# A change to a kernel

A Trainium2 kernel in raw Bass. Each change is traced through the code before it is run; then its result is given, and at the end why.

## The inputs

From the reference program:

~~~python
kernel_name = 'mk_prb_d1_jaxref_r4_87a0d9'
~~~

The reference program's inputs, by name, type and shape:

~~~text
L0_attn_x: float32 [2, 2048, 256]
L0_attn_Wq: float32 [256, 256]
L0_attn_bq: float32 [256]
L0_attn_Wk: float32 [256, 256]
L0_attn_bk: float32 [256]
L0_attn_Wv: float32 [256, 256]
L0_attn_bv: float32 [256]
L0_attn_Wo: float32 [256, 256]
L0_attn_bo: float32 [256]
L0_attn_relative_k: float32 [511, 16]
L0_attn_relative_v: float32 [511, 16]
L0_ffn_router_w: float32 [8, 256]
L0_ffn_gate_w: float32 [8, 256, 512]
L0_ffn_gate_b: float32 [8, 512]
L0_ffn_up_w: float32 [8, 256, 512]
L0_ffn_up_b: float32 [8, 512]
L0_ffn_down_w: float32 [8, 512, 256]
L0_ffn_down_b: float32 [8, 256]
~~~

## The kernel

This version passes the check below. Parts that the changes do not touch are left out, as marked.

~~~python
# ... lines 1 to 8 stand in the diff
P = 128
B, L, D, H, DK = 2, 2048, 256, 16, 16
MAXLEN = 256
TOK = B * L
BH = B * H
NB = L // P
KD = D // P
CH = 512
NCH = TOK // CH
TPC = CH // P
NE, F = 8, 512
FT = F // P
EPS = 1e-5
PARTS = 6 * DK
Q_PLANES = (0, 0, 1, 1, 0, 2)
K_PLANES = (0, 1, 0, 1, 2, 0)
M_LO, M_HI = -6, 2
WIN = (M_HI - M_LO + 1) * P
RELW = WIN + P
REL0 = P * M_LO - (P - 1)
def window(c):
    return max(M_LO, -c), min(M_HI, NB - 1 - c)
def blocks(c):
    lo, hi = window(c)
    return hi - lo + 1
def rel_groups(c):
    return -(-(blocks(c) + 1) // 4)
GROUPS_BH = sum(rel_groups(c) for c in range(NB))
GROUPS_BEFORE = [sum(rel_groups(i) for i in range(c)) for c in range(NB)]
PGROUPS = NB // 4
# ... lines 39 to 45 stand in the diff
def t_group_index(it, k):
    return it * (2 * TGROUPS_BH) + t_group_static(k)
def t_group_static(k):
    c = k % NB
    return (k // NB) * TGROUPS_BH + PGROUPS * c + GROUPS_BEFORE[c]
def evac_plan(c):
    rel = rel_groups(c)
    plan = ["act", "dve", "act", "dve"]
    plan += ["dve"] + ["act"] * (rel - 2) + ["dve"] * (rel > 1)
    return plan
# ... lines 56 to 66 left out
def group_blocks(c, g):
    if g < PGROUPS:
        return range(4 * g, 4 * g + 4)
    n = 4 * (g - PGROUPS)
    return range(n, min(n + 4, blocks(c) + 1))
def segments(c):
    lo, hi = window(c)
    edges = [(0, (c + lo) * P, 1), ((c + lo) * P, (c + hi + 1) * P, 0), ((c + hi + 1) * P, L, 2)]
    out = []
    for bank in range(L // CH):
        for a, z, kind in edges:
# ... lines 78 to 81 left out
def project(nc, hbm, keep):
    with ExitStack() as ctx:
        def sb(name, shape, dt=FP32):
            return ctx.enter_context(nc.sbuf_tensor(name, shape, dt))
        def sem(name):
            return ctx.enter_context(nc.semaphore(name))
# ... lines 88 to 110 left out
        psum = [ctx.enter_context(nc.psum_tensor(f"pa{i}", [P, CH], FP32)) for i in range(8)]
# ... lines 112 to 128 left out
        s_hi = sem("a_high")
# ... lines 130 to 135 left out
        s_id = sem("a_constants")
        s_pre = sem("a_memset")
# ... lines 138 to 142 left out
        def _(sp):
            for t, src in ((wq, hbm["wqT"]), (wk, hbm["wkT"]), (wv, hbm["wvT"]), (wr, hbm["router_wT"])):
                sp.dma_start(t[:, :, :], src.rearrange("(k p) n -> p k n", p=P)).then_inc(s_w, 16)
            for t, src in ((bq, hbm["bq"]), (bk, hbm["bk"])):
                sp.dma_start(t[:, :], src).then_inc(s_w, 16)
            sp.dma_start(rel_ends[:, :], hbm["rel_k_ends"]).then_inc(s_w, 16)
            sp.dma_start(bv[:, :], hbm["bv"].to_broadcast([P, D])).then_inc(s_w, 16)
            sp.dma_start(keep["rv"][:, :, :], hbm["rel_v"].rearrange("(n p) d -> p n d", p=P)).then_inc(s_w, 16)
            sp.dma_start(keep["rv_lo"][:, :], hbm["rel_v"][0:1, :].to_broadcast([P, DK])).then_inc(s_w, 16)
            sp.dma_start(keep["rv_hi"][:, :], hbm["rel_v"][RELW - 1:RELW, :].to_broadcast([P, DK])).then_inc(s_w, 16)
# ... lines 153 to 155 left out
            for s, plane in enumerate(K_PLANES):
                sp.dma_start(keep["rk_stack"][DK * s:DK * (s + 1), :], rk_parts[:, plane, :]).then_inc(s_rkd, 16)
            def pair(gg):
# ... lines 159 to 164 left out
                for par in range(2):
                    g = gg * 2 + par
                    sp.wait_ge(s_xc, g + 2)
                    sp.nop(nofuse=True)
                    sp.dma_start(hbm["xT"][:, :, bass.ds(g * CH, CH)], xc[par][:, :, :]).then_inc(s_xcw[par], 16)
                    for v, (kind, half) in enumerate(full_of):
                        sp.wait_ge(s_pl, g * NFULL + v + 3)
                        sp.nop(nofuse=True)
                        rows = hbm["planes"][kind, :, half * P:(half + 1) * P, bass.ds(g * CH, CH)]
# ... lines 174 to 179 left out
            sp.nop(nofuse=True)
            for i in range(2):
                sp.wait_ge(s_xcw[i], 16 * NCH // 2)
                sp.nop(nofuse=True)
                sp.wait_ge(s_plw[i], 16 * NCH * NFULL // 2)
                sp.nop(nofuse=True)
        @block.gpsimd
        def _(pool):
# ... lines 188 to 202 stand in the diff
                    pool.wait_ge(s_fr, i + 3)
                    pool.nop(nofuse=True)
                    nc.gpsimd.tensor_copy(planes[:, v % 2, 1, :], rest[:, v % 2, :]).then_inc(s_mid, 1)
                    pool.wait_ge(s_mid, i + 1)
                    nc.gpsimd.tensor_tensor(planes[:, v % 2, 2, :], rest[:, v % 2, :], planes[:, v % 2, 1, :],
                                            ALU.subtract).then_inc(s_pl, 1)
        @block.scalar
        def _(act):
            act.sem_inc(s_f, NFULL)
            act.wait_ge(s_kb, 4)
            with act.Fori(0, NCH // 2) as gg:
                for par in range(2):
                    g = gg * 2 + par
                    act.wait_ge(s_mo, g * TPC + TPC)
                    nc.scalar.activation(std[:, par, :], moments[:, par, :, 1], ACT.Sqrt,
                                         bias=eps[:, 0:1]).then_inc(s_std, 1)
                    for v, (kind, half) in enumerate(full_of):
                        act.wait_ge(s_qk, g * 4 + (half if kind == 0 else 2 + half) + 1)
                        act.wait_ge(s_fr, g * NFULL + v + 1)
                        bias, scale = (bq, 1.0) if kind == 0 else (kbias[:, kind - 1, :], DK ** -0.5)
                        nc.scalar.activation(full[:, v % 2, :], qk_ps[half][:, :], ACT.Identity,
                                             bias=bias[:, half:half + 1], scale=scale).then_inc(s_f, 1)
        @block.vector
        def _(dve):
# ... lines 227 to 232 left out
            nc.vector.tensor_scalar(kbias[:, 0, :], bk[:, :], DK ** -0.5, None, ALU.mult).then_inc(s_kb, 1)
            dve.wait_ge(s_kb, 2)
            for e in range(2):
                nc.vector.tensor_scalar(kbias[:, 1 + e, :], kbias[:, 0, :], rel_ends[:, e:e + 1], None,
                                        ALU.add).then_inc(s_kb, 1)
            dve.wait_ge(s_rk, 16)
            nc.vector.tensor_copy(rk_parts[:, 0, :], rk[:, :]).then_inc(s_rkp, 1)
            dve.wait_ge(s_rkp, 1)
            nc.vector.tensor_tensor(rk_rest[:, :], rk[:, :], rk_parts[:, 0, :], ALU.subtract).then_inc(s_rkp, 1)
            dve.wait_ge(s_rkp, 2)
            nc.vector.tensor_copy(rk_parts[:, 1, :], rk_rest[:, :]).then_inc(s_rkp, 1)
# ... lines 244 to 250 stand in the diff
                    dve.wait_ge(s_x[par], gg * 16 + 16)
                    for t in range(TPC):
                        nc.vector.bn_stats(stats[:, t, :], xin[:, par, t, :]).then_inc(s_st, 1)
                    dve.wait_ge(s_st, g * TPC + TPC)
                    dve.nop(nofuse=True)
                    for t in range(TPC):
# ... lines 257 to 260 left out
                    for t in range(TPC):
                        ins = nc.vector.tensor_scalar(xn[:, par, t, :], xin[:, par, t, :], moments[:, par, t, 0:1],
                                                      rstd[:, par, t:t + 1], ALU.subtract, ALU.mult)
                    ins.then_inc(s_xn, 1)
# ... lines 265 to 267 left out
                    for k in range(KD):
                        ins = nc.vector.tensor_copy(xc[par][:, k, :], xt_ps[k][:, :])
                    ins.then_inc(s_xc, 1)
                    for v in range(NFULL):
# ... lines 272 to 275 left out
                        nc.vector.tensor_copy(planes[:, v % 2, 0, :], full[:, v % 2, :]).then_inc(s_hi, 1)
                        dve.wait_ge(s_pl, i + 1)
                        dve.wait_ge(s_hi, i + 1)
                        nc.vector.tensor_tensor(rest[:, v % 2, :], full[:, v % 2, :], planes[:, v % 2, 0, :],
                                                ALU.subtract).then_inc(s_fr, 1)
                    for t in range(TPC):
# ... lines 282 to 288 stand in the diff
                            ins.then_inc(s_ve, 1)
                    dve.wait_ge(s_v, g * 3 + 3)
                    nc.vector.tensor_copy(keep["logits"][:, bass.ds(g * TPC, TPC), :],
                                          r_ps[:, 0:TPC * NE].rearrange("p (t e) -> p t e", t=TPC)).then_inc(s_ve, 1)
            pair(0, True)
            with dve.Fori(1, NCH // 2) as gg:
# ... lines 295 to 301 stand in the diff
                    g = gg * 2 + par
                    pe.wait_ge(s_xn, g + 3)
                    pe.wait_ge(s_xc, g + 1)
                    for k in range(KD):
                        for t in range(TPC):
                            ins = nc.tensor.transpose(xt_ps[k][:, t * P:(t + 1) * P],
                                                      xn[:, par, t, k * P:(k + 1) * P], keep["ident"][:, :])
                    ins.then_inc(s_xt, 1)
                    pe.wait_ge(s_xc, g + 2)
                    for w, half, read in ((wq, 0, 5), (wq, 1, 8), (wk, 0, NFULL + 1), (wk, 1, NFULL + 2)):
                        pe.wait_ge(s_f, g * NFULL + read)
                        for k in range(KD):
                            ins = nc.tensor.matmul(qk_ps[half][:, :], w[:, k, half * P:(half + 1) * P],
                                                   xc[par][:, k, :], start=(k == 0), stop=(k == KD - 1))
                        ins.then_inc(s_qk, 1)
                    for t in range(TPC):
                        if t % 2 == 0:
                            pe.wait_ge(s_ve, g * 3 + t // 2 + 1)
                        for k in range(KD):
                            ins = nc.tensor.matmul(v_ps[t // 2][:, (t % 2) * D:(t % 2 + 1) * D],
                                                   xc[par][:, k, t * P:(t + 1) * P], wv[:, k, :],
                                                   start=(k == 0), stop=(k == KD - 1))
                        if t % 2:
                            ins.then_inc(s_v, 1)
                    pe.wait_ge(s_ve, g * 3 + 3)
                    for t in range(TPC):
                        for k in range(KD):
                            ins = nc.tensor.matmul(r_ps[:, t * NE:(t + 1) * NE], xc[par][:, k, t * P:(t + 1) * P],
                                                   wr[:, k, :], start=(k == 0), stop=(k == KD - 1))
                    ins.then_inc(s_v, 1)
def attend(nc, hbm, keep):
    with ExitStack() as ctx:
        def sb(name, shape, dt=FP32):
            return ctx.enter_context(nc.sbuf_tensor(name, shape, dt))
# ... lines 336 to 359 stand in the diff
        s_g = sem("b_rel_product")
        s_ge = sem("b_rel_on_chip")
        s_gw = [sem(f"b_rel_stored{i}") for i in range(2)]
        s_gr = [sem(f"b_skewed{i}") for i in range(2)]
# ... lines 364 to 370 stand in the diff
        s_ev = {"act": sem("b_t_evac_act"), "dve": sem("b_t_evac_dve")}
        s_pv = sem("b_pt_used")
# ... lines 373 to 384 stand in the diff
            with eng.Fori(0, UNITS // STEP - 1) as it:
                for k in range(PEEL, PEEL + STEP):
                    step(it, k)
            for k in range(PEEL, STEP + LAG_O):
                step(UNITS // STEP - 1, k)
        def exists(it, k):
            return not isinstance(it, int) or 0 <= STEP * it + k < UNITS
        def uses(it, k, slots, inc=1):
            return it * (STEP // slots * inc) + (k // slots + 1) * inc
        def load_stacks(sp, it, head):
            b = head % 2
            for s in range(6):
                rows = bass.ds((it + head // 2) * DK, DK)
                sp.dma_start(q_stack[b][DK * s:DK * (s + 1), :],
                             hbm["planes"][0, Q_PLANES[s], rows, b * L:(b + 1) * L]).then_inc(s_stk[b], 16)
                sp.dma_start(k_stack[b][DK * s:DK * (s + 1), :, :],
                             hbm["planes"][1:4, K_PLANES[s], rows, b * L:(b + 1) * L].rearrange(
# ... lines 402 to 404 left out
        def _(sp):
            load_stacks(sp, 0, 0)
            def step(it, k):
                if k >= 1 and exists(it, k - 1):
                    u = k - 1
                    sp.wait_ge(s_gw[u % 2], uses(it, u, 2, 16))
                    sp.nop(nofuse=True)
                    if u >= 2:
                        sp.wait_ge(s_add, it * (4 * STEP) + 4 * (u - 1))
# ... lines 414 to 439 stand in the diff
                    if k >= 2:
                        sp.wait_ge(s_gr[k % 2], uses(it, k - 2, 2, 16))
                        sp.nop(nofuse=True)
                    w = (blocks(k % NB) + 1) * P
                    sp.dma_start(hbm["rel_scratch"][k % 2, :, 0:w], rel[k % 2][:, 0:w]).then_inc(s_gw[k % 2], 16)
                if k % NB == 6 and exists(it, k + NB):
                    head = k // NB + 1
                    if head >= 2:
                        sp.wait_ge(s_s, it * (4 * STEP) + 4 * NB * (head - 1))
                        sp.nop(nofuse=True)
                    load_stacks(sp, it, head)
            pipeline(sp, step)
# ... lines 452 to 472 stand in the diff
                    pe.wait_ge(s_stk[(k // NB) % 2], it * STK + (k // NB // 2 + 1) * STK)
                bank = (rel_group_index(0, k) + n) % 2
                if rel_group_index(0, k) + n >= 2:
                    pe.wait_ge(s_ge, rel_group_index(it, k) + n - 1)
                j0 = (window(c)[0] - M_LO) * P + n * CH
                w = min(CH, (blocks(c) + 1) * P - n * CH)
                nc.tensor.matmul(g_ps[bank][:, 0:w], q_stack[(k // NB) % 2][:, c * P:(c + 1) * P],
                                 keep["rk_stack"][:, j0:j0 + w], start=True, stop=True).then_inc(s_g, 1)
            def score_bank(it, k, bank):
                c, head = k % NB, k // NB
                if 4 * k + bank >= 2:
                    pe.wait_ge(s_add, it * (4 * STEP) + 4 * k + bank - 1)
                for _, a, z, kind in [s for s in segments(c) if s[0] == bank]:
                    ins = nc.tensor.matmul(s_ps[bank % 2][:, a - bank * CH:z - bank * CH],
                                           q_stack[head % 2][:, c * P:(c + 1) * P],
                                           k_stack[head % 2][:, kind, a:z], start=True, stop=True)
                ins.then_inc(s_s, 1)
            def transposes(it, k, g):
                c = k % NB
                idx = t_group_static(k) + g
                if idx >= 2:
# ... lines 494 to 512 stand in the diff
                    if k >= 2:
                        pe.wait_ge(s_o, it * STEP + k - 1)
# ... lines 515 to 533 stand in the diff
                if k >= LAG_S and exists(it, k - LAG_S):
                    work += [(score_bank, k - LAG_S, bank) for bank in range(4)]
                if exists(it, k):
                    work += [(rel_group, k, n) for n in range(rel_groups(k % NB))]
                u = k - LAG_T
                groups = PGROUPS + rel_groups(u % NB) if u >= 0 and exists(it, u) else 0
# ... lines 540 to 550 left out
        def evacuate(eng_name, eng, it, k, g):
            c = k % NB
            lo, hi = window(c)
            idx = t_group_static(k) + g
            eng.wait_ge(s_t, t_group_index(it, k) + g + 1)
            if idx >= SLOTS_PT:
                eng.wait_ge(s_pv, t_group_index(it, k) + g + 2 - SLOTS_PT)
            blks = group_blocks(c, g)
# ... lines 559 to 574 stand in the diff
            act.wait_ge(s_pad, pad_tensors)
            def rel_evac(it, k, n):
                bank = (rel_group_index(0, k) + n) % 2
                act.wait_ge(s_g, rel_group_index(it, k) + n + 1)
                if n == 0 and k >= 2:
                    act.wait_ge(s_gw[k % 2], uses(it, k - 2, 2, 16))
                w = min(CH, (blocks(k % NB) + 1) * P - n * CH)
# ... lines 582 to 589 stand in the diff
                if exists(it, k):
                    work += list(range(rel_groups(k % NB)))
                u = k - LAG_T
                plan = evac_plan(u % NB) if u >= 0 and exists(it, u) else []
                for g, e in enumerate(plan):
# ... lines 595 to 600 left out
                    if g == 0 and exists(it, k - LAG_E):
                        exponentials(it, k - LAG_E)
# ... lines 603 to 605 left out
                if not plan and k >= LAG_E and exists(it, k - LAG_E):
                    exponentials(it, k - LAG_E)
            pipeline(act, step)
        @block.vector
        def _(dve):
            dve.wait_ge(s_pad, pad_tensors)
            def add_bank(it, k, bank):
                c = k % NB
                lo = window(c)[0]
                dve.wait_ge(s_s, it * (4 * STEP) + 4 * k + bank + 1)
# ... lines 616 to 623 stand in the diff
                for n, (bk_, a, z, kind) in enumerate(segments(c)):
                    if bk_ != bank:
                        continue
# ... lines 627 to 668 stand in the diff
                    if adds:
                        add_bank(it, a, adds.pop(0))
                    if e == "dve":
# ... lines 672 to 679 stand in the diff
                    output(it, o)
            pipeline(dve, step)
def mix(nc, hbm, keep):
    with ExitStack() as ctx:
        def sb(name, shape, dt=FP32):
            return ctx.enter_context(nc.sbuf_tensor(name, shape, dt))
        def sem(name):
            return ctx.enter_context(nc.semaphore(name))
        NT = TOK // P
        logits = keep["logits"]
# ... lines 690 to 692 left out
        attn_tile = [sb(f"attn_tile{i}", [P, H, DK]) for i in range(2)]
# ... lines 694 to 708 left out
        total = sb("total", [P, NT, 1])
# ... lines 710 to 717 left out
        psum = [ctx.enter_context(nc.psum_tensor(f"pc{i}", [P, CH], FP32)) for i in range(8)]
# ... lines 719 to 725 left out
        s_t = sem("c_tile_transposed")
# ... lines 727 to 746 left out
        def _(sp):
# ... lines 748 to 753 left out
            with sp.Fori(0, NT // 2) as tt:
                for par in range(2):
                    sp.wait_ge(s_y, tt * 2 + par + 1)
                    sp.nop(nofuse=True)
                    sp.dma_start(x_res[:, par, :], hbm["x"][bass.ds(tt * (2 * P) + par * P, P), :]).then_inc(s_x[par], 16)
# ... lines 759 to 765 left out
            for c in range(NCH):
                sp.wait_ge(s_ye, (NE - 1) * NT + (c + 1) * TPC + 1)
                sp.nop(nofuse=True)
                sp.dma_start(hbm["out"][c * CH:(c + 1) * CH, :].rearrange("(t p) d -> p t d", p=P),
                             y[:, c * TPC:(c + 1) * TPC, :]).then_inc(s_out, 16)
            sp.wait_ge(s_out, 16 * NCH)
            sp.nop(nofuse=True)
        @block.gpsimd
        def _(pool):
            nc.gpsimd.iota(index_i[:, :, :], pattern=[[0, NT], [1, NE]], base=-NE, channel_multiplier=0).then_inc(s_ix, 1)
# ... lines 776 to 778 left out
        def _(act):
            act.wait_ge(s_r, 2)
            nc.scalar.activation(prob[:, :, :], rest[:, :, :], ACT.Exp).then_inc(s_re, 1)
            act.wait_ge(s_r, ROUTER_LINKS)
            with act.Fori(0, B) as b:
                with act.Fori(0, NB // 2) as cc:
# ... lines 785 to 791 stand in the diff
                    act.wait_ge(s_ew[i], ee * EW + EW)
                    act.wait_ge(s_ye, (ee * 2 + i) * NT + 1)
                    nc.scalar.copy(ge[i][:, :], gates[:, :, ee * 2 + i]).then_inc(s_ge, 1)
                    for c in range(NCH):
                        for f in range(FT):
# ... lines 797 to 799 left out
                            nc.scalar.activation(act_g[f % 2][:, :], psum[f % 2][:, :], ACT.Silu,
                                                 bias=gb[i][:, f:f + 1]).then_inc(s_si, 1)
        @block.vector
        def _(dve):
# ... lines 804 to 808 left out
            def link(ins):
                links[0] += 1
                ins.then_inc(s_r, 1)
# ... lines 812 to 839 left out
            with dve.Fori(0, NT // 2) as tt:
                for par in range(2):
                    n = tt * 2 + par
                    dve.wait_ge(s_t, n + 1)
                    nc.vector.tensor_copy(attn_t[par][:, :, :], psum[par][:, 0:KD * P].rearrange("p (k l) -> p k l", k=KD))
                    nc.vector.tensor_copy(gates_t[par][:, :], psum[par][0:NE + 1, KD * P:(KD + 1) * P]).then_inc(s_te, 1)
                    dve.wait_ge(s_p, n + 1)
                    dve.wait_ge(s_x[par], tt * 16 + 16)
                    nc.vector.tensor_tensor(y[:, n, :], psum[2 + par][:, 0:D], x_res[:, par, :], ALU.add).then_inc(s_y, 1)
            dve.wait_ge(s_y, NT + 2)
            with dve.Fori(0, NE // 2) as ee:
                for i in range(2):
                    dve.wait_ge(s_ew[i], ee * EW + EW)
                    dve.wait_ge(s_ge, ee * 2 + i + 1)
                    for c in range(NCH):
                        for f in range(FT):
# ... lines 856 to 858 left out
                            nc.vector.scalar_tensor_tensor(out=hid[c % 2][:, f, :], in0=psum[2 + f % 2][:, :],
                                                           scalar=ub[i][:, f:f + 1], in1=act_g[f % 2][:, :],
                                                           op0=ALU.add, op1=ALU.mult).then_inc(s_h, 1)
                        for t in range(TPC):
# ... lines 863 to 865 left out
                            nc.vector.scalar_tensor_tensor(out=y[:, tile, :], in0=psum[4 + t][:, 0:D],
                                                           scalar=ge[i][:, tile:tile + 1], in1=y[:, tile, :],
                                                           op0=ALU.mult, op1=ALU.add).then_inc(s_ye, 1)
        @block.tensor
        def _(pe):
            pe.wait_ge(s_w, 48)
            with pe.Fori(0, NT // 2) as tt:
                for par in range(2):
# ... lines 874 to 878 left out
                        nc.tensor.transpose(psum[par][:, k * P:(k + 1) * P], flat[:, k * P:(k + 1) * P], keep["ident"][:, :])
                    nc.tensor.transpose(psum[par][0:NE + 1, KD * P:(KD + 1) * P], gates_tile[par][:, :],
                                        keep["ident"][:, :]).then_inc(s_t, 1)
# ... lines 882 to 889 left out
            with pe.Fori(0, NE // 2) as ee:
                for i in range(2):
                    pe.wait_ge(s_ew[i], ee * EW + EW)
                    for c in range(NCH):
                        for f in range(FT):
                            n = ee * (2 * NCH * FT) + (i * NCH + c) * FT + f
                            pe.wait_ge(s_h, n + 1)
                            for w, bank in ((gw, f % 2), (uw, 2 + f % 2)):
                                for k in range(KD):
                                    ins = nc.tensor.matmul(psum[bank][:, :], w[i][:, k, f * P:(f + 1) * P],
                                                           xT[:, k, c * CH:(c + 1) * CH], start=(k == 0), stop=(k == KD - 1))
                                ins.then_inc(s_gu, 1)
                        for f in range(FT):
                            pe.wait_ge(s_h, ee * (2 * NCH * FT) + (i * NCH + c) * FT + f + 3)
                            for t in range(TPC):
                                if f == 0 and not (i == 0 and c == 0):
                                    pe.wait_ge(s_ye, ee * (2 * NT) + i * NT + (c - 1) * TPC + t + 2)
                                if f == 0 and i == 0 and c == 0 and t == 0:
                                    pe.wait_ge(s_ye, ee * (2 * NT) + 1)
                                ins = nc.tensor.matmul(psum[4 + t][:, 0:D], hid[c % 2][:, f, t * P:(t + 1) * P],
                                                       dw[i][:, f, :], start=(f == 0), stop=(f == FT - 1))
                                if f == FT - 1:
                                    ins.then_inc(s_d, 1)
ROUTER_LINKS = 2 + 4 + 11 + 7
def program(nc, hbm):
    with ExitStack() as ctx:
        def sb(name, shape, dt=FP32):
            return ctx.enter_context(nc.sbuf_tensor(name, shape, dt))
# ... lines 918 to 938 stand in the diff
def kernel(**inputs):
    import numpy as np
    import concourse.bacc as bacc
    from concourse.bass_utils import run_bass_kernel_spmd
    def a(name):
        return np.asarray(inputs[name])
    row = np.arange(RELW) + REL0 + MAXLEN - 1
    row = np.clip(np.where(row < 0, row + 2 * MAXLEN - 1, row), 0, 2 * MAXLEN - 2)
    rel_k, rel_v = a("L0_attn_relative_k")[row], a("L0_attn_relative_v")[row]
    arrays = {
# ... lines 949 to 952 left out
        "rel_kT": rel_k.T, "rel_k_ends": np.tile(rel_k[[0, -1]].T, (P // DK, 1)), "rel_v": rel_v,
# ... lines 954 to 961 left out
    hbm = {n: nc.dram_tensor(f"in_{n}", v.shape, mybir.dt.from_np(v.dtype), kind="ExternalInput").ap()
           for n, v in arrays.items()}
# ... lines 964 to 967 left out
~~~

## The check

Each version is built for the chip and then run in the instruction-level simulator with its race detector on. The run must end, and the outputs must be finite and agree with the reference within bounds. A version can fail by a data race, a semaphore race, a deadlock, NaN or inf, wrong values, a read of memory that it has not written, or a refusal by the build. The simulator fills memory that was never written with NaN and refuses most reads of bytes that still belong to an earlier tile.

## Change 1, to the kernel above

~~~diff
--- before.py
+++ after.py
@@ -1,8 +1,10 @@
+import math
 from contextlib import ExitStack
 import concourse.bass as bass
 from concourse import mybir
 FP32 = mybir.dt.float32
 BF16 = mybir.dt.bfloat16
+FP16 = mybir.dt.float16
 ALU = mybir.AluOpType
 ACT = mybir.ActivationFunctionType
 AX = mybir.AxisListType
@@ -39,7 +41,9 @@
 TGROUPS_BH = PGROUPS * NB + GROUPS_BH
 STEP = 2 * NB
 UNITS = BH * NB
-LAG_S, LAG_E, LAG_T, LAG_O = 2, 3, 5, 6
+LAG_S, LAG_E, LAG_T, LAG_O = 2, 3, 6, 7
+VC = DK + 2
+PROB_SCALE_LN = 12 * math.log(2.0)
 PEEL = 9
 def rel_group_index(it, k):
     return it * (2 * GROUPS_BH) + (k // NB) * GROUPS_BH + GROUPS_BEFORE[k % NB]
@@ -188,15 +192,14 @@
             pool.sem_inc(s_pl, 2)
             ident, mask = keep["ident"], keep["mask"]
             nc.gpsimd.memset(ident[:, :], 0.0).then_inc(s_pre, 1)
-            nc.gpsimd.memset(mask[:, :, :], 1.0).then_inc(s_pre, 1)
-            nc.gpsimd.memset(keep["v"][:, :, :, :], 1.0).then_inc(s_id, 1)
+            nc.gpsimd.memset(mask[:, :, :, :], 1.0).then_inc(s_pre, 1)
             pool.wait_ge(s_pre, 2)
             nc.gpsimd.affine_select(out=ident[:, :], in_=ident[:, :], compare_op=ALU.not_equal,
                                     fill=1.0, base=0, pattern=[[-1, P]], channel_multiplier=1).then_inc(s_id, 1)
-            nc.gpsimd.affine_select(out=mask[:, 0, :], in_=mask[:, 0, :], compare_op=ALU.is_ge,
-                                    fill=0.0, base=-(P - 1), pattern=[[1, P]], channel_multiplier=1).then_inc(s_id, 1)
-            nc.gpsimd.affine_select(out=mask[:, 1, :], in_=mask[:, 1, :], compare_op=ALU.is_ge,
-                                    fill=0.0, base=P - 2, pattern=[[-1, P]], channel_multiplier=-1).then_inc(s_id, 1)
+            nc.gpsimd.affine_select(out=mask[:, 0, :, :], in_=mask[:, 0, :, :], compare_op=ALU.is_ge,
+                                    fill=0.0, base=-(P - 1), pattern=[[0, 2], [1, P]], channel_multiplier=1).then_inc(s_id, 1)
+            nc.gpsimd.affine_select(out=mask[:, 1, :, :], in_=mask[:, 1, :, :], compare_op=ALU.is_ge,
+                                    fill=0.0, base=P - 2, pattern=[[0, 2], [-1, P]], channel_multiplier=-1).then_inc(s_id, 1)
             with pool.Fori(0, NCH) as g:
                 for v in range(NFULL):
                     i = g * NFULL + v
@@ -244,7 +247,6 @@
             dve.wait_ge(s_rkp, 3)
             nc.vector.tensor_tensor(rk_parts[:, 2, :], rk_rest[:, :], rk_parts[:, 1, :],
                                     ALU.subtract).then_inc(s_rkp, 1)
-            dve.wait_ge(s_id, 1)
             def pair(gg, first):
                 for par in range(2):
                     g = gg * 2 + par
@@ -282,7 +284,7 @@
                         if t % 2 == 0:
                             dve.wait_ge(s_v, g * 3 + t // 2 + 1)
                         ins = nc.vector.tensor_tensor(
-                            keep["v"][:, :, g * TPC + t, 1:1 + DK],
+                            keep["v"][:, :, g * TPC + t, :],
                             v_ps[t // 2][:, (t % 2) * D:(t % 2 + 1) * D].rearrange("p (h d) -> p h d", h=H),
                             bv[:, :].rearrange("p (h d) -> p h d", h=H), ALU.add)
                         if t % 2:
@@ -295,7 +297,7 @@
                 pair(gg, False)
         @block.tensor
         def _(pe):
-            pe.wait_ge(s_id, 2)
+            pe.wait_ge(s_id, 3)
             pe.wait_ge(s_w, 16 * weights)
             with pe.Fori(0, NCH // 2) as gg:
                 for par in range(2):
@@ -336,24 +338,33 @@
         def sem(name):
             return ctx.enter_context(nc.semaphore(name))
         SLOTS_P, SLOTS_PT = 4, 3
+        PROBW = WIN + 2 * P
         q_stack = [sb(f"q_stack{i}", [PARTS, L], BF16) for i in range(2)]
         k_stack = [sb(f"k_stack{i}", [PARTS, 3, L], BF16) for i in range(2)]
-        v_head = [sb(f"v_head{i}", [P, NB, DK + 2]) for i in range(2)]
+        v_head = [sb(f"v_head{i}", [P, NB, 3, VC], BF16) for i in range(2)]
+        v_rest = sb("v_rest", [P, NB, DK])
+        rv_parts = sb("rv_parts", [P, RELW // P, 3, DK], BF16)
+        rv_rest = sb("rv_rest", [P, RELW // P, DK])
+        ident16 = sb("ident16", [P, P], FP16)
         rel = [sb(f"rel{i}", [P, RELW]) for i in range(2)]
         skewed = [sb(f"skewed{i}", [P, WIN]) for i in range(2)]
-        probs = [sb(f"probs{i}", [P, L + 2 * P]) for i in range(SLOTS_P)]
-        unskewed = [sb(f"unskewed{i}", [P, RELW]) for i in range(2)]
-        pt = [sb(f"pt{i}", [P, CH]) for i in range(SLOTS_PT)]
+        scores = [sb(f"scores{i}", [P, L]) for i in range(SLOTS_P)]
+        probs = [sb(f"probs{i}", [P, 2, L + 2 * P], FP16) for i in range(SLOTS_P)]
+        unskewed = [sb(f"unskewed{i}", [P, 2, RELW], FP16) for i in range(2)]
+        pt = [sb(f"pt{i}", [P, 2, CH], FP16) for i in range(SLOTS_PT)]
+        no_values = sb("no_values", [P, 3 * VC], BF16)
         zeros = sb("zeros", [P, CH])
         part_max = sb("part_max", [P, 2, 8])
         neg_max = sb("neg_max", [P, 2])
+        exp_bias = sb("exp_bias", [P, 2])
         row_sum = sb("row_sum", [P, 8])
         inv_sum = sb("inv_sum", [P, 2])
+        o_sum = sb("o_sum", [P, 2, VC])
         o_lo = sb("o_lo", [P, 2, DK])
         o_hi = sb("o_hi", [P, 2, DK])
-        psum = [ctx.enter_context(nc.psum_tensor(f"pb{i}", [P, CH], FP32)) for i in range(8)]
-        g_ps, s_ps, t_ps, o_ps = psum[0:2], psum[2:4], psum[4:6], psum[6:8]
-        attn = keep["attn"]
+        psum = [ctx.enter_context(nc.psum_tensor(f"pb{i}", [P, CH], FP32)) for i in range(6)]
+        g_ps, s_ps, o_ps = psum[0:2], psum[2:4], psum[4:6]
+        t_ps = [ctx.enter_context(nc.psum_tensor(f"pt_ps{i}", [P, 2, CH], FP16)) for i in range(2)]
         s_pad = sem("b_pads")
         s_stk = [sem(f"b_stacks{i}") for i in range(2)]
         s_vh = sem("b_v_head")
@@ -364,7 +375,12 @@
         s_s = sem("b_scores")
         s_add = sem("b_scores_added")
         s_nm = sem("b_neg_max")
+        s_rm = sem("b_raw_max")
         s_exp = sem("b_exp")
+        s_hi = sem("b_high")
+        s_lo = sem("b_low")
+        s_vp = sem("b_v_parts")
+        s_rv = sem("b_rel_v_parts")
         s_pw = [sem(f"b_probs_stored{i}") for i in range(2)]
         s_pr = [sem(f"b_unskewed{i}") for i in range(2)]
         s_t = sem("b_transposed")
@@ -373,12 +389,12 @@
         s_o1 = sem("b_out_scaled")
         s_o = sem("b_out_read")
         block = ctx.enter_context(nc.Block())
-        pad_tensors = 2 * SLOTS_P + 1
+        pad_tensors = 2 * SLOTS_P + 2
         def skew_src(slot, width):
             return bass.AP(hbm["rel_scratch"].tensor, slot * P * RELW + P - 1, [[RELW - 1, P], [1, width]])
-        PROBW = WIN + 2 * P
         def unskew_src(slot, width):
-            return bass.AP(hbm["prob_scratch"].tensor, slot * P * PROBW + 1, [[PROBW + 1, P], [1, width]])
+            return bass.AP(hbm["prob_scratch"].tensor, slot * P * 2 * PROBW + 1,
+                           [[2 * PROBW + 1, P], [PROBW, 2], [1, width]])
         def pipeline(eng, step):
             for k in range(PEEL):
                 step(0, k)
@@ -414,26 +430,26 @@
                         sp.nop(nofuse=True)
                     w = blocks(u % NB) * P
                     sp.dma_start(skewed[u % 2][:, 0:w], skew_src(u % 2, w)).then_inc(s_gr[u % 2], 16)
-                if k >= 4 and exists(it, k - 4):
-                    u = k - 4
+                if k >= 5 and exists(it, k - 5):
+                    u = k - 5
                     sp.wait_ge(s_pw[u % 2], uses(it, u, 2, 16))
                     sp.nop(nofuse=True)
                     if u >= 2:
                         sp.wait_ge(s_t, t_group_index(it, u - 1))
                         sp.nop(nofuse=True)
                     w = (blocks(u % NB) + 1) * P
-                    sp.dma_start(unskewed[u % 2][:, 0:w], unskew_src(u % 2, w)).then_inc(s_pr[u % 2], 16)
-                if k >= 3 and exists(it, k - 3):
-                    u = k - 3
+                    sp.dma_start(unskewed[u % 2][:, :, 0:w], unskew_src(u % 2, w)).then_inc(s_pr[u % 2], 16)
+                if k >= 4 and exists(it, k - 4):
+                    u = k - 4
                     c = u % NB
-                    sp.wait_ge(s_exp, it * STEP + u + 1)
+                    sp.wait_ge(s_lo, it * STEP + u + 1)
                     sp.nop(nofuse=True)
                     if u >= 2:
                         sp.wait_ge(s_pr[u % 2], uses(it, u - 2, 2, 16))
                         sp.nop(nofuse=True)
                     col, w = (c + window(c)[0]) * P, (blocks(c) + 2) * P
-                    sp.dma_start(hbm["prob_scratch"][u % 2, :, 0:w],
-                                 probs[u % SLOTS_P][:, col:col + w]).then_inc(s_pw[u % 2], 16)
+                    sp.dma_start(hbm["prob_scratch"][u % 2, :, :, 0:w],
+                                 probs[u % SLOTS_P][:, :, col:col + w]).then_inc(s_pw[u % 2], 16)
                 if exists(it, k):
                     sp.wait_ge(s_ge, rel_group_index(it, k + 1))
                     sp.nop(nofuse=True)
@@ -452,21 +468,55 @@
         @block.gpsimd
         def _(pool):
             nc.gpsimd.memset(zeros[:, :], 0.0).then_inc(s_pad, 1)
+            nc.gpsimd.memset(no_values[:, :], 0.0).then_inc(s_pad, 1)
             for i in range(SLOTS_P):
-                nc.gpsimd.memset(probs[i][:, 0:P], 0.0).then_inc(s_pad, 1)
-                nc.gpsimd.memset(probs[i][:, P + L:], 0.0).then_inc(s_pad, 1)
+                nc.gpsimd.memset(probs[i][:, :, 0:P], 0.0).then_inc(s_pad, 1)
+                nc.gpsimd.memset(probs[i][:, :, P + L:], 0.0).then_inc(s_pad, 1)
+            nc.gpsimd.tensor_copy(ident16[:, :], keep["ident"][:, :]).then_inc(s_rv, 1)
+            for i in range(2):
+                for col in (0, VC - 1):
+                    nc.gpsimd.memset(v_head[i][:, :, 0, col:col + 1], 1.0)
+                    ins = nc.gpsimd.memset(v_head[i][:, :, 1:3, col:col + 1], 0.0)
+            nc.gpsimd.tensor_copy(rv_parts[:, :, 0, :], keep["rv"][:, :, :]).then_inc(s_rv, 1)
+            pool.wait_ge(s_rv, 2)
+            nc.gpsimd.tensor_tensor(rv_rest[:, :, :], keep["rv"][:, :, :], rv_parts[:, :, 0, :],
+                                    ALU.subtract).then_inc(s_rv, 1)
+            pool.wait_ge(s_rv, 3)
+            nc.gpsimd.tensor_copy(rv_parts[:, :, 1, :], rv_rest[:, :, :]).then_inc(s_rv, 1)
+            pool.wait_ge(s_rv, 4)
+            nc.gpsimd.tensor_tensor(rv_parts[:, :, 2, :], rv_rest[:, :, :], rv_parts[:, :, 1, :],
+                                    ALU.subtract).then_inc(s_rv, 1)
+            def v_parts(it, head):
+                v = keep["v"][:, it + head // 2, (head % 2) * NB:(head % 2 + 1) * NB, :]
+                parts = v_head[head % 2]
+                n = it * 6 + head * 3
+                if head >= 1:
+                    pool.wait_ge(s_pv, t_group_index(it, (head - 1) * NB) + 1)
+                    pool.nop(nofuse=True)
+                nc.gpsimd.tensor_copy(parts[:, :, 0, 1:1 + DK], v).then_inc(s_vp, 1)
+                pool.wait_ge(s_vp, n + 1)
+                pool.nop(nofuse=True)
+                nc.gpsimd.tensor_tensor(v_rest[:, :, :], v, parts[:, :, 0, 1:1 + DK], ALU.subtract).then_inc(s_vp, 1)
+                pool.wait_ge(s_vp, n + 2)
+                pool.nop(nofuse=True)
+                nc.gpsimd.tensor_copy(parts[:, :, 1, 1:1 + DK], v_rest[:, :, :]).then_inc(s_vp, 1)
+                pool.wait_ge(s_vp, n + 3)
+                nc.gpsimd.tensor_tensor(parts[:, :, 2, 1:1 + DK], v_rest[:, :, :], parts[:, :, 1, 1:1 + DK],
+                                        ALU.subtract).then_inc(s_vh, 1)
             def step(it, k):
                 if k % NB == 0 and exists(it, k):
-                    head = k // NB
-                    if head >= 1:
-                        pool.wait_ge(s_pv, t_group_index(it, (head - 1) * NB) + 1)
-                        pool.nop(nofuse=True)
-                    nc.gpsimd.tensor_copy(v_head[head % 2][:, :, :], keep["v"][:, it + head // 2, (head % 2) * NB:(head % 2 + 1) * NB, :]).then_inc(s_vh, 1)
+                    v_parts(it, k // NB)
+                u = k - LAG_E
+                if u >= 0 and exists(it, u):
+                    pool.wait_ge(s_hi, it * STEP + u + 1)
+                    nc.gpsimd.tensor_tensor(probs[u % SLOTS_P][:, 1, P:P + L], scores[u % SLOTS_P][:, :],
+                                            probs[u % SLOTS_P][:, 0, P:P + L], ALU.subtract).then_inc(s_lo, 1)
             pipeline(pool, step)
         @block.tensor
         def _(pe):
             pe.sem_inc(s_pv, 1)
             pe.wait_ge(s_pad, pad_tensors)
+            pe.wait_ge(s_rv, 5)
             def rel_group(it, k, n):
                 c = k % NB
                 if n == 0 and c == 0:
@@ -494,19 +544,21 @@
                     e, n = evac_of(it, k, g - 2)
                     pe.wait_ge(s_ev[e], n)
                 if g == 0:
-                    pe.wait_ge(s_exp, it * STEP + k + 1)
+                    pe.wait_ge(s_lo, it * STEP + k + 1)
                 if g == PGROUPS:
                     pe.wait_ge(s_pr[k % 2], uses(it, k, 2, 16))
-                for i, blk in enumerate(group_blocks(c, g)):
-                    src = probs[k % SLOTS_P][:, (1 + blk) * P:(2 + blk) * P] if g < PGROUPS else \
-                        unskewed[k % 2][:, blk * P:(blk + 1) * P]
-                    ins = nc.tensor.transpose(t_ps[idx % 2][:, i * P:(i + 1) * P], src, keep["ident"][:, :])
+                for part in range(2):
+                    for i, blk in enumerate(group_blocks(c, g)):
+                        src = probs[k % SLOTS_P][:, part, (1 + blk) * P:(2 + blk) * P] if g < PGROUPS else \
+                            unskewed[k % 2][:, part, blk * P:(blk + 1) * P]
+                        ins = nc.tensor.transpose(t_ps[idx % 2][:, part, i * P:(i + 1) * P], src, ident16[:, :])
                 ins.then_inc(s_t, 1)
             def values(it, k, g):
                 c, head = k % NB, k // NB
                 lo, hi = window(c)
                 idx = t_group_static(k) + g
-                out = o_ps[k % 2]
+                out = o_ps[k % 2][:, 0:3 * VC].rearrange("p (r n) -> p r n", r=3)
+                src = pt[idx % SLOTS_PT]
                 if g == 0:
                     if c == 0:
                         pe.wait_ge(s_vh, it * 2 + head + 1)
@@ -515,19 +567,19 @@
                 e, n = evac_of(it, k, g)
                 pe.wait_ge(s_ev[e], n)
                 if g == 0:
-                    nc.tensor.matmul(out[:, 0:DK + 2], pt[idx % SLOTS_PT][:, 0:P], zeros[:, 0:DK + 2],
-                                     start=True, stop=False)
+                    nc.tensor.matmul(o_ps[k % 2][:, 0:3 * VC], src[:, 0, 0:P], no_values[:, :], start=True, stop=False)
                 last_group = g == PGROUPS + rel_groups(c) - 1
                 blks = group_blocks(c, g)
                 for i, blk in enumerate(blks):
                     if g < PGROUPS:
                         a, z = (0, DK + 1) if blk < c + lo else (1, DK + 2) if blk > c + hi else (1, DK + 1)
-                        rhs = v_head[head % 2][:, blk, a:z]
+                        rhs = v_head[head % 2][:, blk, :, a:z]
                     else:
                         a, z = 1, DK + 1
-                        rhs = keep["rv"][:, blk + lo - M_LO, :]
-                    ins = nc.tensor.matmul(out[:, a:z], pt[idx % SLOTS_PT][:, i * P:(i + 1) * P], rhs, start=False,
-                                           stop=last_group and i == len(blks) - 1)
+                        rhs = rv_parts[:, blk + lo - M_LO, :, :]
+                    for part in range(2):
+                        ins = nc.tensor.matmul(out[:, :, a:z], src[:, part, i * P:(i + 1) * P], rhs, start=False,
+                                               stop=last_group and i == len(blks) - 1 and part == 1)
                 ins.then_inc(s_pv, 1)
             def step(it, k):
                 work = []
@@ -559,16 +611,17 @@
             dst, src = pt[idx % SLOTS_PT], t_ps[idx % 2]
             a, z = 0, len(blks) * P
             if eng_name == "act":
-                nc.scalar.copy(dst[:, a:z], src[:, a:z]).then_inc(s_ev["act"], 1)
+                nc.scalar.copy(dst[:, :, a:z], src[:, :, a:z]).then_inc(s_ev["act"], 1)
                 return
             if g == PGROUPS and lo == M_LO and c + lo > 0:
-                nc.vector.tensor_tensor(dst[:, 0:P], src[:, 0:P], keep["mask"][:, 0, :], ALU.mult)
+                ins = nc.vector.tensor_tensor(dst[:, :, 0:P], src[:, :, 0:P], keep["mask"][:, 0, :, :], ALU.mult)
                 a = P
             if g == PGROUPS + rel_groups(c) - 1 and hi == M_HI and c + hi < NB - 1:
                 z -= P
-                ins = nc.vector.tensor_tensor(dst[:, z:z + P], src[:, z:z + P], keep["mask"][:, 1, :], ALU.mult)
+                ins = nc.vector.tensor_tensor(dst[:, :, z:z + P], src[:, :, z:z + P], keep["mask"][:, 1, :, :],
+                                              ALU.mult)
             if a < z:
-                ins = nc.vector.tensor_copy(dst[:, a:z], src[:, a:z])
+                ins = nc.vector.tensor_copy(dst[:, :, a:z], src[:, :, a:z])
             ins.then_inc(s_ev["dve"], 1)
         @block.scalar
         def _(act):
@@ -582,8 +635,8 @@
                 nc.scalar.copy(rel[k % 2][:, n * CH:n * CH + w], g_ps[bank][:, 0:w]).then_inc(s_ge, 1)
             def exponentials(it, k):
                 act.wait_ge(s_nm, it * STEP + k + 1)
-                nc.scalar.activation(probs[k % SLOTS_P][:, P:P + L], probs[k % SLOTS_P][:, P:P + L], ACT.Exp,
-                                     bias=neg_max[:, k % 2:k % 2 + 1],
+                nc.scalar.activation(scores[k % SLOTS_P][:, :], scores[k % SLOTS_P][:, :], ACT.Exp,
+                                     bias=exp_bias[:, k % 2:k % 2 + 1],
                                      accum_out=row_sum[:, k % 8:k % 8 + 1]).then_inc(s_exp, 1)
             def step(it, k):
                 work = [None] * 4 if k >= LAG_S and exists(it, k - LAG_S) else []
@@ -616,8 +669,7 @@
                 if bank == 0:
                     dve.wait_ge(s_gr[k % 2], uses(it, k, 2, 16))
                     if k >= SLOTS_P:
-                        dve.wait_ge(s_pw[k % 2], uses(it, k - SLOTS_P, 2, 16))
-                        dve.wait_ge(s_t, t_group_index(it, k - SLOTS_P + 1))
+                        dve.wait_ge(s_lo, it * STEP + k - SLOTS_P + 1)
                     if k >= 2:
                         dve.wait_ge(s_exp, it * STEP + k - 1)
                 dve.nop(nofuse=True)
@@ -627,42 +679,54 @@
                     col = a - (c + lo) * P
                     other = skewed[k % 2][:, col:col + z - a] if kind == 0 else zeros[:, 0:z - a]
                     ins = nc.vector.tensor_tensor_reduce(
-                        out=probs[k % SLOTS_P][:, P + a:P + z], in0=s_ps[bank % 2][:, a - bank * CH:z - bank * CH],
+                        out=scores[k % SLOTS_P][:, a:z], in0=s_ps[bank % 2][:, a - bank * CH:z - bank * CH],
                         in1=other, scale=1.0, scalar=-3.0e38, op0=ALU.add, op1=ALU.max,
                         accum_out=part_max[:, k % 2, n:n + 1])
                 ins.then_inc(s_add, 1)
             def maximum(it, k):
                 dve.wait_ge(s_add, it * (4 * STEP) + 4 * k + 4)
                 nc.vector.tensor_reduce(neg_max[:, k % 2:k % 2 + 1], part_max[:, k % 2, 0:len(segments(k % NB))],
-                                        axis=AX.X, op=ALU.max, negate=True).then_inc(s_nm, 1)
+                                        axis=AX.X, op=ALU.max, negate=True).then_inc(s_rm, 1)
+                dve.wait_ge(s_rm, it * STEP + k + 1)
+                nc.vector.tensor_scalar(exp_bias[:, k % 2:k % 2 + 1], neg_max[:, k % 2:k % 2 + 1], PROB_SCALE_LN,
+                                        None, ALU.add).then_inc(s_nm, 1)
+            def high_part(it, k):
+                dve.wait_ge(s_exp, it * STEP + k + 1)
+                if k >= SLOTS_P:
+                    dve.wait_ge(s_pw[k % 2], uses(it, k - SLOTS_P, 2, 16))
+                    dve.wait_ge(s_t, t_group_index(it, k - SLOTS_P + 1))
+                nc.vector.tensor_copy(probs[k % SLOTS_P][:, 0, P:P + L], scores[k % SLOTS_P][:, :]).then_inc(s_hi, 1)
             def output(it, k):
                 c, head = k % NB, k // NB
                 lo, hi = window(c)
-                o = o_ps[k % 2]
-                n = it * (3 * STEP) + 3 * k
+                o = o_ps[k % 2][:, 0:3 * VC].rearrange("p (r n) -> p n r", r=3)
+                total = o_sum[:, k % 2, :]
+                n = it * (4 * STEP) + 4 * k
                 dve.wait_ge(s_pv, t_group_index(it, k + 1) + 1)
                 nc.vector.reciprocal(inv_sum[:, k % 2:k % 2 + 1], row_sum[:, k % 8:k % 8 + 1]).then_inc(s_o1, 1)
+                nc.vector.tensor_reduce(total, o, axis=AX.X, op=ALU.add).then_inc(s_o1, 1)
+                dve.wait_ge(s_o1, n + 2)
                 left = c + lo > 0
                 right = c + hi < NB - 1
                 if left:
-                    nc.vector.scalar_tensor_tensor(out=o_lo[:, k % 2, :], in0=keep["rv_lo"][:, :], scalar=o[:, 0:1],
-                                                   in1=o[:, 1:1 + DK], op0=ALU.mult, op1=ALU.add).then_inc(s_o1, 1)
+                    nc.vector.scalar_tensor_tensor(out=o_lo[:, k % 2, :], in0=keep["rv_lo"][:, :], scalar=total[:, 0:1],
+                                                   in1=total[:, 1:1 + DK], op0=ALU.mult, op1=ALU.add).then_inc(s_o1, 1)
                 else:
-                    nc.vector.tensor_copy(o_lo[:, k % 2, :], o[:, 1:1 + DK]).then_inc(s_o1, 1)
-                dve.wait_ge(s_o1, n + 2)
+                    nc.vector.tensor_copy(o_lo[:, k % 2, :], total[:, 1:1 + DK]).then_inc(s_o1, 1)
+                dve.wait_ge(s_o1, n + 3)
                 res = o_lo
                 if right:
                     nc.vector.scalar_tensor_tensor(out=o_hi[:, k % 2, :], in0=keep["rv_hi"][:, :],
-                                                   scalar=o[:, 1 + DK:2 + DK], in1=o_lo[:, k % 2, :],
+                                                   scalar=total[:, 1 + DK:2 + DK], in1=o_lo[:, k % 2, :],
                                                    op0=ALU.mult, op1=ALU.add).then_inc(s_o1, 1)
                     res = o_hi
-                    dve.wait_ge(s_o1, n + 3)
+                    dve.wait_ge(s_o1, n + 4)
                 else:
                     dve.sem_inc(s_o1, 1)
-                nc.vector.tensor_scalar(attn[:, it + head // 2, head % 2, c, :], res[:, k % 2, :], inv_sum[:, k % 2:k % 2 + 1],
+                nc.vector.tensor_scalar(keep["v"][:, it + head // 2, (head % 2) * NB + c, :], res[:, k % 2, :], inv_sum[:, k % 2:k % 2 + 1],
                                         None, ALU.mult).then_inc(s_o, 1)
             def step(it, k):
-                a, t, o = k - LAG_S, k - LAG_T, k - LAG_O
+                a, h, t, o = k - LAG_S, k - LAG_E, k - LAG_T, k - LAG_O
                 adds = list(range(4)) if a >= 0 and exists(it, a) else []
                 plan = evac_plan(t % NB) if t >= 0 and exists(it, t) else []
                 for g, e in enumerate(plan):
@@ -672,8 +736,12 @@
                         evacuate("dve", dve, it, t, g)
                     if g == 1 and o >= 0:
                         output(it, o)
+                    if g == 2 and exists(it, h):
+                        high_part(it, h)
                 for bank in adds:
                     add_bank(it, a, bank)
+                if not plan and h >= 0 and exists(it, h):
+                    high_part(it, h)
                 if a >= 0 and exists(it, a):
                     maximum(it, a)
                 if not plan and o >= 0 and exists(it, o):
@@ -785,7 +853,7 @@
                     for par in range(2):
                         n = b * NB + cc * 2 + par
                         act.wait_ge(s_te, n + 1)
-                        nc.scalar.copy(attn_tile[par][:, :, :], keep["attn"][:, :, b, cc * 2 + par, :])
+                        nc.scalar.copy(attn_tile[par][:, :, :], keep["v"][:, :, n, :])
                         nc.scalar.copy(gates_tile[par][:, :], gates[:, n, :]).then_inc(s_in, 1)
             with act.Fori(0, NE // 2) as ee:
                 for i in range(2):
@@ -918,21 +986,20 @@
         keep = {
             "ident": sb("ident", [P, P]),
             "logits": sb("logits", [P, TOK // P, NE]),
-            "attn": sb("attn", [P, H, B, NB, DK]),
+            "v": sb("v_all", [P, H, B * NB, DK]),
         }
         hbm["xT"] = nc.dram_tensor("xT_scratch", (P, KD, TOK), FP32, kind="Internal").ap()
         hbm["planes"] = nc.dram_tensor("planes_scratch", (4, 3, D, TOK), BF16, kind="Internal").ap()
         hbm["rel_scratch"] = nc.dram_tensor("rel_scratch", (2, P, RELW), FP32, kind="Internal").ap()
-        hbm["prob_scratch"] = nc.dram_tensor("prob_scratch", (2, P, WIN + 2 * P), FP32, kind="Internal").ap()
+        hbm["prob_scratch"] = nc.dram_tensor("prob_scratch", (2, P, 2, WIN + 2 * P), FP16, kind="Internal").ap()
         with ExitStack() as inner:
             def sbi(name, shape, dt=FP32):
                 return inner.enter_context(nc.sbuf_tensor(name, shape, dt))
-            keep["v"] = sbi("v_all", [P, H, B * NB, DK + 2])
             keep["rk_stack"] = sbi("rk_stack", [PARTS, RELW], BF16)
             keep["rv"] = sbi("rv", [P, RELW // P, DK])
             keep["rv_lo"] = sbi("rv_lo", [P, DK])
             keep["rv_hi"] = sbi("rv_hi", [P, DK])
-            keep["mask"] = sbi("mask", [P, 2, P])
+            keep["mask"] = sbi("mask", [P, 2, 2, P], FP16)
             project(nc, hbm, keep)
             attend(nc, hbm, keep)
         mix(nc, hbm, keep)
~~~

### Trace

1. Hunks in diff order.
- Header: adds `math`, FP16. Lags become T=6 and O=7; VC=18 and PROB_SCALE_LN are added; PEEL stays 9.
- `project` pool: mask becomes [P,2,2,P] FP16, the memset of `keep["v"]` goes, and s_id totals 3.
- `project` DVE/PE: the DVE wait on s_id goes, v is written 16 wide, PE waits s_id 3.
- `attend` buffers: bf16 parts, separate fp32 `scores`, FP16 `probs`/`unskewed`/`pt` with two planes; six fp32 banks plus two FP16 `t_ps`.
- New semaphores s_rm, s_hi, s_lo, s_vp, s_rv; pad_tensors 10; new `unskew_src`.
- SP: unskew load moves to k-5, store to k-4.
- Pool: setup, `v_parts`, low part.
- PE: FP16 transposes, three-part values.
- Evacuation, exp, DVE `high_part`, `output`; attention results go into `keep["v"]`, which `mix` reads.
- `program`: v moves to the outer scope, scratch becomes FP16.

2. Project constants. Does anything still rely on the removed v memset? The DVE now writes all 16 columns of every `g * TPC + t`, so the old ones columns are not needed there; they are rebuilt in `v_head`. s_id gets three increments (ident and two mask selects), so `pe.wait_ge(s_id, 3)` is reachable and covers ident. Pattern `[[0, 2], [1, P]]` repeats the mask over both planes. The removed DVE wait only ordered its v writes after that memset.

3. Space. WIN=1152, RELW=1280. Per partition: stacks 32768, v_head 3456, v_rest and rv pieces 2624, ident16 256, rel 10240, skewed 9216, scores 32768, probs 36864, unskewed 10240, pt 6144, zeros and the rest about 2.7 KB, keep about 38.7 KB. The sum is near 186 KB, under the roughly 208 KiB that the Trainium skill's SBUF page gives as usable. PSUM: 6 × 2048 plus 2 × (2·512·2 = 2048) fills exactly eight banks.

4. Pool setup. s_pad receives zeros, no_values and eight pads: 10 = 2·4+2. s_rv: ident16 1, then rv parts 2, 3, 4, 5, each dependent step behind a wait; PE waits 5. The `ins` of the v_head memsets is never given an increment. Can PE read the ones too early? PE reads v_head only after `pe.wait_ge(s_vh, ...)`, raised by a later Pool instruction. The GPSIMD page states that a core takes N+1 after its share of N and that completion needs all eight cores, so that increment follows the memsets.

5. `v_parts`. Head 0 at k=0: n=0, s_vp 1, 2, 3, then s_vh 1. Head 1 at k=16: n=3. Head 2 at k=32: n=6, which equals the next iteration's base. Overwriting v_head[0] at head 2 waits `s_pv >= t_group_index(it, 16) + 1`; with the initial `sem_inc(s_pv, 1)` that means all value groups through unit 15 finished. v_rest is rewritten after a wait on a later Pool instruction's completion. In the tail, k=32 does not exist for it=15.

6. Do results written into `keep["v"]` destroy values still needed? `output` for a head waits s_pv; PE's values waited s_vh; s_vh follows the last `v_parts` step, and every read of v by that head precedes it. Other heads occupy other slices. `mix` index n = b·16 + c matches `(head % 2) * NB + c`, and v is now in the outer scope.

7. Score chain, unit k. `add_bank` writes scores[k%4] after `s_lo >= k-3`, so unit k-4's low part, the last reader, is done. `maximum` gives s_rm, waits it, writes exp_bias, increments s_nm. exp_bias[k%2] is rewritten by unit k+2, whose bank 0 waited `s_exp` for unit k. Exp yields at most 4096, finite in FP16; row_sum has the same factor, so the division removes it.

8. High and low parts. `high_part` waits s_exp, then for k≥4 s_pw of unit k-4 and s_t through unit k-4, before overwriting plane 0. Does the Pool write of plane 1 carry those guards? It waits s_hi, which comes after them. Store and transposes wait s_lo, which implies s_hi. Waits use k ≥ 4; the loop's first h is 9-3=6, so the compile-time condition holds there. For o, 9-7=2 satisfies `o >= 0` too, so PEEL=9 remains enough.

9. Scratch address. Row p, plane q, column j: `1 + p*(2*PROBW+1) + q*PROBW + j` lands in row p, plane q, column 1+p+j. The largest is 127+w, inside the stored w+128 columns. Unskewed slot reuse waits s_t through unit u-2; scratch reuse waits s_pr of u-2. Each parity semaphore therefore has only one DMA in flight.

10. Deadlock? At step k the DVE evacuates t=k-6, outputs k-7, runs high k-3 at g==2, adds k-2. High k-3 needs exp k-3 (ACT step k, at g==0), whose s_nm came in DVE step k-1; it also needs the store of k-7 (SP step k-3) and transposes of k-7 (PE step k-1). Transposes of k-6 need the unskew load in SP step k-1 and lo k-6 from Pool step k-3. SP's store of k-4 needs lo k-4, from DVE and Pool step k-1. Add k-2 bank 0 needs lo k-6 and exp k-4. All point backwards, or forward within one step in a compatible order. First trips: k=3 has an empty plan, so high 0 runs after the adds, and ACT's exp 0 waits for s_nm from DVE step 2. Tail: h exists to k=34, the plan is nonempty until k=37, output 31 at k=38. The printed part of PE's `step` stops before the interleaving of values; the lag difference T to O is unchanged at one.

11. PE operands. Transposes are FP16 in, FP16 identity, FP16 out; each run is 128 elements at a 256-byte multiple, the case in which the PSUM page says each element lands at its own address. Values: pt FP16 stationary against bf16 moving; neither is fp32, and the Trainium skill does not list that mixture as forbidden or allowed, which leaves a small risk. `no_values` starts 54 columns; later matmuls write [P,3,w] subsets with start=False and matching rhs shapes. Only one group uses that bank, and its reuse waits s_o.

12. Evacuation and output. Mask multiplies are [P,2,128] on all three operands; `ins` is now defined even when a equals z. Output: s_o1 gets four increments per unit (reciprocal, reduce, lo, hi or `sem_inc`), with waits n+2, n+3, n+4 from n = 4k. The reduce views o as p n r and sums over r into 18 fp32 values; columns 0 and 17 give the left and right sums, since only part 0 holds ones. inv_sum is covered by n+2. row_sum[k%8] is next written for unit k+8, whose maximum follows output k on the DVE.

13. Weighing. No fault emerged. The riskiest new access is the Pool write of probs plane 1 over a slot being stored or transposed; it closes through `pool.wait_ge(s_hi, it * STEP + u + 1)` behind the DVE's s_pw and s_t waits. Remaining doubt is the mixed FP16/bf16 matmul and the unseen PE interleaving. The forecast is a pass.

Verdict before the run: it passes the check (chance of passing: 84 in 100).

### Result

The version passed the check.

## Why change 1 passed

A near version was refused by the build:

~~~text
AssertionError: ran out of SBUF while allocating tensor pt1 (dt.float16[128, 2, 512]); need 2048B, have 928B (base=228416, top=229344)
  line 1033, in kernel: program(nc, hbm)
  line 1005, in program: attend(nc, hbm, keep)
  line 354, in attend: pt = [sb(f"pt{i}", [P, 2, CH], FP16) for i in range(SLOTS_PT)]
  line 337, in sb: return ctx.enter_context(nc.sbuf_tensor(name, shape, dt))
~~~

From that version to this one:

~~~diff
--- before.py
+++ after.py
@@ -366,5 +366,4 @@
         g_ps, s_ps, o_ps = psum[0:2], psum[2:4], psum[4:6]
         t_ps = [ctx.enter_context(nc.psum_tensor(f"pt_ps{i}", [P, 2, CH], FP16)) for i in range(2)]
-        attn = keep["attn"]
         s_pad = sem("b_pads")
         s_stk = [sem(f"b_stacks{i}") for i in range(2)]
@@ -497,4 +496,5 @@
                 nc.gpsimd.tensor_copy(parts[:, :, 0, 1:1 + DK], v).then_inc(s_vp, 1)
                 pool.wait_ge(s_vp, n + 1)
+                pool.nop(nofuse=True)
                 nc.gpsimd.tensor_tensor(v_rest[:, :, :], v, parts[:, :, 0, 1:1 + DK], ALU.subtract).then_inc(s_vp, 1)
                 pool.wait_ge(s_vp, n + 2)
@@ -724,5 +724,5 @@
                 else:
                     dve.sem_inc(s_o1, 1)
-                nc.vector.tensor_scalar(attn[:, it + head // 2, head % 2, c, :], res[:, k % 2, :], inv_sum[:, k % 2:k % 2 + 1],
+                nc.vector.tensor_scalar(keep["v"][:, it + head // 2, (head % 2) * NB + c, :], res[:, k % 2, :], inv_sum[:, k % 2:k % 2 + 1],
                                         None, ALU.mult).then_inc(s_o, 1)
             def step(it, k):
@@ -854,5 +854,5 @@
                         n = b * NB + cc * 2 + par
                         act.wait_ge(s_te, n + 1)
-                        nc.scalar.copy(attn_tile[par][:, :, :], keep["attn"][:, :, b, cc * 2 + par, :])
+                        nc.scalar.copy(attn_tile[par][:, :, :], keep["v"][:, :, n, :])
                         nc.scalar.copy(gates_tile[par][:, :], gates[:, n, :]).then_inc(s_in, 1)
             with act.Fori(0, NE // 2) as ee:
@@ -987,5 +987,5 @@
             "ident": sb("ident", [P, P]),
             "logits": sb("logits", [P, TOK // P, NE]),
-            "attn": sb("attn", [P, H, B, NB, DK]),
+            "v": sb("v_all", [P, H, B * NB, DK]),
         }
         hbm["xT"] = nc.dram_tensor("xT_scratch", (P, KD, TOK), FP32, kind="Internal").ap()
@@ -996,5 +996,4 @@
             def sbi(name, shape, dt=FP32):
                 return inner.enter_context(nc.sbuf_tensor(name, shape, dt))
-            keep["v"] = sbi("v_all", [P, H, B * NB, DK])
             keep["rk_stack"] = sbi("rk_stack", [PARTS, RELW], BF16)
             keep["rv"] = sbi("rv", [P, RELW // P, DK])
~~~

The version most easily breaks at space: FP16 planes are added beside four fp32 `scores` tensors. In the near version both `"attn": sb("attn", [P, H, B, NB, DK])` and `keep["v"] = sbi("v_all", [P, H, B * NB, DK])` stood. Each takes 16·32·16·4 = 32768 bytes per partition, and the message shows `pt1` needing 2048 bytes with 228416 of 229344 taken.

The tensors printed before `pt1` total 179136 bytes in this version. With `attn` they make 211904, and 16512 more bytes reach the message's base. That extra is likely the 16 KiB descriptor scratch named by the SBUF page, plus 128. With one tensor the whole sum is 185908 + 16512 = 202420, leaving about 26,800.

The deciding rule, all live tensors must fit below `top`, comes from the message.

Sharing is sound because `output` writes `keep["v"][:, it + head // 2, (head % 2) * NB + c, :]` only after its `s_pv` wait. The value matmuls behind it wait for `s_vh`, the increment on the last `v_parts` instruction, after which that slice is not read as values. `mix` reads `keep["v"][:, :, n, :]` with n = 16b + c, the same slot, and `"v"` now lives in the outer scope.

The trace in hindsight. Step 3 decided it together with step 6: the space closes, and the reuse of `keep["v"]` that makes it close is ordered. Step 3's "near 186 KB" recounts to 185908 bytes. Step 10 rested partly on PE's left-out interleaving of value work, and step 11 left the FP16 by bf16 matmul open; the pass settles both for the checker, while the matmul on a chip is not run. Step 13 named the Pool write as the riskiest access, although the near version shows the space was the tighter limit.

To carry over. When a change adds buffers and merges two large tensors into one, add up the bytes per partition with and without the merge, then check for each slice that every read of its old contents precedes the first overwrite of that slice and that the later reader uses the same index and scope.
